# A change to a kernel

A Trainium2 kernel in Tile. Each change is traced through the code before it is run; then its result is given, and at the end why.

## The kernel

This version passes the check below.

~~~python
from contextlib import ExitStack
import concourse.bass as bass
import concourse.tile as tile
from concourse import mybir
from concourse.masks import make_identity
from concourse._compat import with_exitstack
F32 = mybir.dt.float32
F32R = mybir.dt.float32r
BF16 = mybir.dt.bfloat16
I32 = mybir.dt.int32
U16 = mybir.dt.uint16
AF = mybir.ActivationFunctionType
ALU = mybir.AluOpType
AX = mybir.AxisListType
P = 128
HEADS = 8
HD = 32
GROUP = 4
N_KINDS = 4
EPS = 1e-5
SLOPE = 0.2
NEG_INF = -9000000000000000.0
MASKED = -1e30
BY_BLOCKS = (0, 1, 4, 5)
def place_of(h):
    return (h // 2 % 2) * P + (h // 4) * 2 * HD + (h % 2) * HD
FLOOR = 1e28
def by_chunk(place):
    return place.rearrange("p (c n) -> p c n", n=P)
@with_exitstack
def gnn_kernel(
    ctx: ExitStack,
    tc: tile.TileContext,
    x: bass.AP,
    adj: bass.AP,
    wq: bass.AP,
    bq: bass.AP,
    wk: bass.AP,
    bk: bass.AP,
    wv: bass.AP,
    bv: bass.AP,
    wo: bass.AP,
    bo: bass.AP,
    a_0: bass.AP,
    a_1: bass.AP,
    a_2: bass.AP,
    a_3: bass.AP,
    out: bass.AP,
):
    nc = tc.nc
    B, N, D = x.shape
    NT = N // P
    NC = D // P
    SCALE = HD ** (-0.5)
    HALF = 512
    NB = P // HD
    LAG = NT + 1
    LEAD = NT + 1
    KEY_STEPS = (6, 9, 10, 13, 16, 20, 22, 24)
    KEPT = LAG + 1
    const = ctx.enter_context(tc.tile_pool(name="const", bufs=1))
    graph = ctx.enter_context(tc.tile_pool(name="graph", bufs=2))
    keys = ctx.enter_context(tc.tile_pool(name="keys", bufs=1))
    work = ctx.enter_context(tc.tile_pool(name="work", bufs=2))
    ptp = ctx.enter_context(tc.tile_pool(name="ptp", bufs=7))
    dram = ctx.enter_context(tc.tile_pool(name="dram", bufs=2, space=bass.MemoryType.DRAM))
    small = ctx.enter_context(tc.tile_pool(name="small", bufs=4))
    ps_s = ctx.enter_context(tc.tile_pool(name="ps_s", bufs=1, space=bass.MemoryType.PSUM))
    ps_tr = ctx.enter_context(tc.tile_pool(name="ps_tr", bufs=2, space=bass.MemoryType.PSUM))
    ps_acc = ctx.enter_context(tc.tile_pool(name="ps_acc", bufs=2, space=bass.MemoryType.PSUM))
    banks = [ps_acc.tile([P, 2, D], F32, tag=f"acc{i}", name=f"acc{i}", bufs=1) for i in range(2)]
    sums_place, brief, early, late = (banks[i // 2][:, i % 2, :] for i in range(4))
    sides = [ps_s.tile([P, N], F32, tag=f"s{i}", name=f"s{i}") for i in range(2)]
    ident = const.tile([P, P], F32, name="ident")
    make_identity(nc, ident)
    less_half = const.tile([P, 1], F32, name="less_half")
    nc.vector.memset(less_half, -0.5)
    bq_t = const.tile([P, NC], F32, name="bq_t")
    bk_t = const.tile([P, NC], F32, name="bk_t")
    a_t = const.tile([P, NC, N_KINDS], F32, name="a_t")
    bv_t = const.tile([P, D], F32, name="bv_t")
    bo_t = const.tile([P, D], F32, name="bo_t")
    def load_biases():
        with nc.allow_non_contiguous_dma(reason="a few hundred elements, once"):
            nc.sync.dma_start(out=bq_t, in_=bq.rearrange("(c p) -> p c", p=P))
            nc.sync.dma_start(out=bk_t, in_=bk.rearrange("(c p) -> p c", p=P))
            for k, a in enumerate((a_0, a_1, a_2, a_3)):
                nc.sync.dma_start(out=a_t[:, :, k], in_=a.rearrange("(c p) o -> p (c o)", p=P))
        for i in range(2):
            nc.sync.dma_start(
                out=bv_t[:, i * P : (i + 1) * P].rearrange("p (r d) -> p r d", r=2),
                in_=bv.rearrange("(r i d) -> i r d", i=2, r=2)[i].partition_broadcast(P),
            )
        nc.sync.dma_start(out=bo_t, in_=bo.partition_broadcast(P))
    weight_rows = {}
    def load_weights():
        for w, name in ((wk, "wkT"), (wq, "wqT"), (wv, "wvT"), (wo, "woT")):
            weight_rows[name] = work.tile([P, NC, D], F32, tag="p", name=f"{name}_rows", bufs=4)
            nc.sync.dma_start(out=weight_rows[name], in_=w.rearrange("(c p) f -> p c f", p=P))
    def transposed_weight(name):
        rows = weight_rows[name]
        wt = const.tile([P, NC, D], F32, name=name)
        tr = ps_tr.tile([P, 4, P], F32, tag="tr", name=f"{name}_tr")
        for fc in range(NC):
            for oc in range(NC):
                nc.tensor.transpose(tr[:, fc * NC + oc, :], rows[:, oc, fc * P : (fc + 1) * P], ident)
        if name == "wvT":
            for fc in range(NC):
                nc.vector.tensor_copy(
                    wt[:, fc].rearrange("p (i r d) -> p r i d", i=2, r=2),
                    tr[:, fc * NC : (fc + 1) * NC].rearrange("p r (i d) -> p r i d", i=2),
                )
        else:
            nc.vector.tensor_copy(wt.rearrange("p c f -> p (c f)"), tr.rearrange("p c f -> p (c f)"))
        return wt
    def norm_of(mv):
        g = nc.gpsimd
        n = mv.shape[1]
        def place(name, dtype=F32):
            if n <= 4:
                return small.tile([P, 4], dtype, tag=name, name=name)[:, :n]
            places.append(name)
            return many[:, len(places) * n - n : len(places) * n].bitcast(dtype)
        places = []
        if n > 4:
            many = work.tile([P, D], F32, tag="ot", name="many", bufs=1)
        ve = place("ve")
        g.tensor_scalar(ve, mv[:, :, 1], EPS, None, ALU.add)
        half = place("half")
        g.tensor_scalar(half, ve, -0.5, None, ALU.mult)
        first = place("first", I32)
        g.tensor_scalar(first, ve.bitcast(I32), -0.5, float(0x5F3759DF), ALU.mult, ALU.add)
        r = place("r")
        g.tensor_copy(r, first.bitcast(F32))
        for _ in range(3):
            sq = place("sq")
            g.tensor_tensor(sq, r, r, ALU.mult)
            g.tensor_tensor(sq, sq, half, ALU.mult)
            g.tensor_scalar(sq, sq, 1.5, None, ALU.add)
            g.tensor_tensor(r, r, sq, ALU.mult)
        shift = place("shift")
        g.tensor_tensor(shift, mv[:, :, 0], r, ALU.mult)
        g.tensor_scalar(shift, shift, -1.0, None, ALU.mult)
        return r, shift
    def stats_place(n):
        if n > 4:
            return work.tile([P, n, nc.vector.BN_AGGR_DIM], F32, tag="oT", name="mv", bufs=1)
        return small.tile([P, 4, nc.vector.BN_AGGR_DIM], F32, tag="mv", name="mv")[:, :n, :]
    def stats_of(xt, mv):
        st = small.tile([P, nc.vector.BN_STATS_DIM], F32, tag="bnst")
        nc.vector.bn_stats(out=st, in_=xt)
        nc.vector.bn_aggr(out=mv, in_=st)
    qds, kds, vs, keysets, weights = {}, {}, {}, {}, {}
    class Piece:
        def __init__(self, b, first, n=1):
            self.b, self.first, self.n = b, first, n
            self.cols = slice(first * P, (first + n) * P)
            self.projected, self.halved, self.again, self.queries = [], [], [], []
            self.tags = ("xin", "h0", "hT", "halves", "hTm") if n == 1 else ("pT", "pT", "qt", "p", "blocks")
        def buffer(self, i, shape, dtype=F32):
            tag = self.tags[i]
            if tag == "pT":
                return ptp.tile(shape, dtype, tag=tag, name=tag)
            bufs = {"p": 4, "blocks": 3, "halves": 4, "qt": 2, "xin": 2}.get(tag, 1)
            return work.tile(shape, dtype, tag=tag, name=tag, bufs=bufs)
        def load(self, queue=nc.gpsimd):
            self.x = self.buffer(0, [P, self.n, D])
            queue.dma_start(
                out=self.x, in_=x[self.b, self.cols, :].rearrange("(t p) d -> p t d", p=P)
            )
        def stats(self):
            mv = stats_place(self.n)
            for t in range(self.n):
                stats_of(self.x[:, t, :], mv[:, t, :])
            self.norm = norm_of(mv)
        def normed(self):
            r, shift = self.norm
            self.h = self.buffer(1, [P, self.n, D])
            for t in range(self.n):
                nc.scalar.activation(
                    self.h[:, t, :], self.x[:, t, :], AF.Relu,
                    bias=shift[:, t : t + 1], scale=r[:, t : t + 1],
                )
        def turn(self):
            self.hT = self.buffer(2, [P, NC, self.n * P])
            self.hTm = self.buffer(4, [P, NC, self.n * P])
            for c in range(NC):
                if self.n > 1:
                    tr = ps_tr.tile([P, self.n, P], F32, tag="tr", name="trn0")
                elif c == 0:
                    tr = by_chunk(late)
                for t in range(self.n):
                    nc.tensor.transpose(
                        tr[:, c if self.n == 1 else t, :], self.h[:, t, c * P : (c + 1) * P], ident
                    )
                if self.n > 1:
                    nc.scalar.copy(self.hT[:, c, :], tr.rearrange("p t n -> p (t n)"))
                    nc.vector.tensor_copy(
                        self.hTm[:, c, :].rearrange("p (t k b) -> p t k b", t=self.n, b=NB),
                        tr.rearrange("p t (b k) -> p t k b", b=NB),
                    )
            self.h_ps = tr
        def turned(self):
            nc.scalar.copy(self.hT, self.h_ps)
            nc.scalar.copy(
                self.hTm.rearrange("p c (k b) -> p c k b", b=NB),
                self.h_ps.rearrange("p c (b k) -> p c k b", b=NB),
            )
        def project(self, which, oc):
            wT, bias = ((weights["wkT"], bk_t), (weights["wqT"], bq_t))[which]
            b, w = self.b, self.n * P
            if b not in kds:
                kds[b] = dram.tile([NC, P, 2, 2, N], F32, tag="kd", name=f"kd_{b}")
            if b not in qds and which == 1:
                qds[b] = dram.tile([NT, NC, P, 2, 2, P], F32, tag="qd", name=f"qd_{b}")
            if self.n > 1:
                ps = ps_tr.tile([P, w], F32, tag="tr", name="proj")
            else:
                ps = (late, early)[which][:, oc * P : (oc + 1) * P]
            for fc in range(NC):
                nc.tensor.matmul(
                    ps,
                    lhsT=wT[:, fc, oc * P : (oc + 1) * P],
                    rhs=(self.hT, self.hTm)[which][:, fc, :],
                    start=(fc == 0),
                    stop=(fc == NC - 1),
                )
            self.projected.append((which, oc, ps, bias))
        def high(self):
            which, oc, ps, bias = self.projected.pop(0)
            halves = self.buffer(3, [P, 2 * self.n * P], F32R)
            order = "p (w t n) -> p w t n" if which == 0 else "p (t w n) -> p w t n"
            parts = halves.rearrange(order, w=2, n=P)
            ps = ps.rearrange("p (t n) -> p t n", n=P)
            nc.scalar.activation(parts[:, 0], ps, AF.Identity, bias=bias[:, oc : oc + 1])
            self.halved.append((which, oc, ps, bias, halves, parts))
        def split(self):
            which, oc, ps, bias, halves, parts = self.halved.pop(0)
            nc.vector.scalar_tensor_tensor(
                parts[:, 1], ps, bias[:, oc : oc + 1], parts[:, 0].bitcast(F32), ALU.add, ALU.subtract
            )
            halves = halves.bitcast(F32)
            if which == 0:
                self.write_keys(oc, halves, nc.sync, 0)
                if self.n > 1:
                    self.write_keys(oc, halves, nc.scalar, 1)
                self.again.append((oc, halves))
            elif self.n > 1:
                to = qds[self.b][self.first : self.first + self.n, oc]
                for twice in range(2):
                    (nc.sync, nc.scalar)[twice].dma_start(
                        out=to[:, :, twice].rearrange("t p w n -> p t (w n)"),
                        in_=halves.rearrange("p (t x) -> p t x", t=self.n),
                    )
            else:
                self.queries.append((oc, halves))
        def write_queries(self):
            for oc, halves in self.queries:
                nc.sync.dma_start(
                    out=qds[self.b][self.first, oc].rearrange("p u w n -> p u (w n)"),
                    in_=halves.unsqueeze(1).to_broadcast([P, 2, 2 * P]),
                )
        def write_keys(self, oc, halves, queue, twice):
            queue.dma_start(
                out=kds[self.b][oc, :, :, twice, self.cols],
                in_=halves.rearrange("p (w n) -> p w n", w=2),
            )
        def write_again(self):
            while self.again:
                oc, halves = self.again.pop(0)
                self.write_keys(oc, halves, nc.gpsimd, 1)
        def values(self):
            b = self.b
            if b not in vs:
                vs[b] = graph.tile([P, NT, D], F32, tag="v", name=f"v_{b}")
            for t in range(self.n):
                ps = late if self.n == 1 else ps_tr.tile([P, D], F32, tag="tr", name="vproj")
                self.vproj = ps
                for i, hT in enumerate((self.hTm, self.hT)):
                    for fc in range(NC):
                        nc.tensor.matmul(
                            ps[:, i * P : (i + 1) * P],
                            lhsT=hT[:, fc, t * P : (t + 1) * P],
                            rhs=weights["wvT"][:, fc, i * P : (i + 1) * P],
                            start=(fc == 0),
                            stop=(fc == NC - 1),
                        )
                if self.n > 1:
                    self.biased(t)
        def biased(self, t=0):
            nc.vector.tensor_tensor(vs[self.b][:, self.first + t, :], self.vproj, bv_t, ALU.add)
    def load_key(b, h):
        kt = keys.tile([P, N], F32R, tag=f"k{h}", name=f"k{h}_{b}")
        c, r = divmod(h, GROUP)
        (nc.sync, nc.gpsimd)[b > 0].dma_start(
            out=kt.bitcast(F32),
            in_=kds[b][c, r * HD : (r + 1) * HD].rearrange("d w u n -> (d w u) n"),
        )
        keysets.setdefault(b, {})[h] = kt
    def mixed(rows):
        return rows.rearrange("(b k) n -> k b n", b=NB)
    def in_order(rows):
        return rows.rearrange("(k b) n -> b k n", b=NB)
    def blocks_of(p):
        blocks = work.tile([P, NB, NT, HD], F32, tag="blocks", bufs=3)
        nc.vector.transpose(blocks.rearrange("p b j q -> p j b q"), p)
        return blocks.rearrange("p b j q -> p b (j q)")
    def placed(blocks, pT):
        for a in range(NB):
            nc.sync.dma_start(
                out=pT[:, a * NT * HD : (a + 1) * NT * HD], in_=blocks[a * HD : (a + 1) * HD]
            )
        return pT.rearrange("p (a j q) -> p j a q", a=NB, j=NT)
    h1s, x1ds, masks = {}, {}, {}
    h1T = const.tile([P, NC, N], F32, name="h1T")
    mirror = const.tile([P, NT // 2, NT // 2, P], F32, name="mirror")
    def mirrored(t, first, end):
        half = NT // 2
        if t >= half:
            return [mirror[:, first - t - 1 : end - t - 1, t - half, :]]
        places = []
        for j in range(first, min(end, half)):
            row, at = (half - 1, t) if j == half - 1 else (half - 2, t + j - 1)
            places.append(mirror[:, row, at : at + 1, :])
        if end > half:
            places.append(mirror[:, t, max(first, half) - half : end - half, :])
        return places
    def mirrored_block(t, j):
        return mirrored(t, j, j + 1)[0][:, 0, :]
    kinds_seen = const.tile([P, B * NT], F32, name="kinds_seen")
    class Attend:
        def __init__(self, b, t):
            self.b, self.t = b, t
            self.rows = slice(t * P, (t + 1) * P)
            self.probs, self.turned = {}, {}
        def load_queries(self):
            self.qt = work.tile([P, HEADS, P], F32R, tag="qt")
            q = qds[self.b][self.t].rearrange("c (r d) u w n -> (d u w) (c r) n", d=HD)
            nc.sync.dma_start(out=self.qt.bitcast(F32), in_=q)
        def load(self):
            self.adj = work.tile([P, N], I32, tag="adj", bufs=1)
            (nc.gpsimd if self.b + self.t else nc.sync).dma_start(
                out=self.adj, in_=mixed(adj[self.b, self.rows, :])
            )
        def load_nodes(self):
            self.xb = work.tile([P, D], F32, tag="xb", bufs=1)
            nc.gpsimd.dma_start(out=self.xb, in_=mixed(x[self.b, self.rows, :]))
        def mask(self):
            nc.gpsimd.tensor_scalar(self.neg, self.adj, 0.0, MASKED, ALU.is_equal, ALU.mult)
            self.sums = small.tile([P, HEADS], F32, tag="sums")
        def add_bias(self):
            nc.gpsimd.tensor_tensor(self.xb, self.xb, bo_t, ALU.add)
        def flag(self):
            i = self.b * NT + self.t
            self.neg = work.tile([P, N], BF16, tag="neg", bufs=KEPT)
            masks[self.b, self.t] = self.neg
            nc.scalar.activation(
                self.neg, self.adj, AF.Square, bias=less_half, accum_out=kinds_seen[:, i : i + 1]
            )
        def scores(self, h):
            self.ps = sides[h in (3, 5, 7)]
            for nh in range(N // HALF):
                cols = slice(nh * HALF, (nh + 1) * HALF)
                nc.tensor.matmul(
                    self.ps[:, cols],
                    lhsT=self.qt[:, h, :],
                    rhs=keysets[self.b][h][:, cols],
                    start=True,
                    stop=True,
                )
        def softmax_max(self, h):
            p = work.tile([P, N], F32, tag="p", bufs=4)
            nmx = small.tile([P, 1], F32, tag="nmx")
            nc.vector.tensor_tensor_reduce(
                out=p, in0=sides[h in (3, 5, 7)], in1=self.neg, scale=-SCALE, scalar=FLOOR,
                op0=ALU.add, op1=ALU.min, accum_out=nmx,
            )
            self.probs[h] = (p, nmx)
        def softmax_exp(self, h):
            p, nmx = self.probs[h]
            nc.scalar.activation(p, p, AF.Exp, bias=nmx, scale=-1.0, accum_out=self.sums[:, h : h + 1])
        def turn(self, h, half):
            if half == 0:
                self.turned[h] = ptp.tile([P, NT, P], F32, tag="pT", name="pT")
            turn_half(self.probs[h][0], self.turned[h], half)
        def turn_blocks(self, h):
            self.blocks = blocks_of(self.probs[h][0])
        def place_blocks(self, h):
            self.turned[h] = placed(self.blocks, ptp.tile([P, N], F32, tag="pT", name="pT"))
        def reciprocals(self):
            rec = small.tile([P, HEADS], F32, tag="rec")
            nc.vector.tensor_scalar(rec, self.sums, 1e-30, None, ALU.max)
            nc.vector.reciprocal(rec, rec)
            self.wide = work.tile([P, HEADS, HD], F32, tag="wide", bufs=1)
            nc.gpsimd.tensor_copy(self.wide, rec.unsqueeze(2).to_broadcast([P, HEADS, HD]))
        def turn_reciprocals(self):
            self.rec_ps = by_chunk(brief)
            for g in range(NC):
                heads = self.wide[:, g * GROUP : (g + 1) * GROUP, :]
                nc.tensor.transpose(self.rec_ps[:, g, :], heads.rearrange("p g d -> p (g d)"), ident)
        def turned_reciprocals(self):
            self.recT = work.tile([P, NC, P], F32, tag="recT", bufs=1)
            nc.scalar.copy(self.recT, self.rec_ps)
        def combine(self, g):
            for j in range(NT):
                for r in range(GROUP):
                    h = g * GROUP + r
                    nc.tensor.matmul(
                        sums_place[r * HD : (r + 1) * HD, g * P : (g + 1) * P],
                        lhsT=vs[self.b][:, j, place_of(h) : place_of(h) + HD],
                        rhs=self.turned[h][:, j],
                        start=(j == 0),
                        stop=(j == NT - 1),
                    )
        def combined(self):
            self.oT = work.tile([P, NC, P], F32, tag="oT", bufs=1)
            nc.vector.tensor_tensor(self.oT, by_chunk(sums_place), self.recT, ALU.mult)
        def output(self):
            self.y = late
            for g in range(NC):
                nc.tensor.matmul(
                    self.y, lhsT=self.oT[:, g, :], rhs=weights["woT"][:, g, :], start=(g == 0), stop=(g == NC - 1)
                )
        def residual(self):
            self.x1 = work.tile([P, D], F32, tag="x1", bufs=1)
            nc.vector.tensor_tensor(self.x1, self.y, self.xb, ALU.add)
        def keep(self):
            if self.t == 0:
                x1ds[self.b] = dram.tile([N, D], F32, tag=f"x1d{self.b}", name=f"x1d_{self.b}", bufs=1)
            nc.sync.dma_start(out=x1ds[self.b][self.rows, :], in_=self.x1)
        def normed(self):
            if self.t == 0:
                h1s[self.b] = graph.tile([P, NT, D], F32, tag="h1", name=f"h1_{self.b}")
            r, shift = self.norm
            nc.scalar.activation(
                h1s[self.b][:, self.t, :], self.x1, AF.Relu, bias=shift[:, 0:1], scale=r[:, 0:1]
            )
        def turn_normed(self):
            tr = by_chunk(early)
            for c in range(NC):
                nc.tensor.transpose(tr[:, c, :], h1s[self.b][:, self.t, c * P : (c + 1) * P], ident)
            self.h1_ps = tr
        def turned_normed(self):
            nc.scalar.copy(
                h1T[:, :, self.rows].rearrange("p c (b k) -> p c b k", b=NB),
                self.h1_ps.rearrange("p c (k b) -> p c b k", b=NB),
            )
    def norms(tile_0, piece):
        both = [(a, x) for a, x in ((tile_0, tile_0 and tile_0.x1), (piece, piece and piece.x[:, 0, :])) if a]
        if both:
            mv = stats_place(len(both))
            for i, (_, xt) in enumerate(both):
                stats_of(xt, mv[:, i, :])
            r, shift = norm_of(mv)
            for i, (a, _) in enumerate(both):
                a.norm = r[:, i : i + 1], shift[:, i : i + 1]
    def turn_half(p, pT, half, copy=nc.scalar.copy):
        tr = ps_tr.tile([P, 4, P], F32, tag="tr", name="trp")
        for j in range(4):
            jj = half * 4 + j
            nc.tensor.transpose(tr[:, j, :], p[:, jj * P : (jj + 1) * P], ident)
        copy(pT[:, half * 4 : half * 4 + 4, :], tr)
    class Edges:
        def __init__(self, b, t, last=False):
            self.b, self.t, self.last = b, t, last
            self.rows = slice(t * P, (t + 1) * P)
            self.side = sides[t % 2 if last else 1]
            self.tags = {"sel": ("p", 4), "pT1": ("pT", 7)} if last else {}
            if last and t % 2:
                self.tags |= {"ha": ("hT", 1), "x1b": ("x1", 1)}
        def buffer(self, tag, shape):
            tag, bufs = self.tags.get(tag, (tag, 1))
            return (ptp if tag in ("pT", "pT1") else work).tile(shape, F32, tag=tag, name=tag, bufs=bufs)
        def prepare(self):
            self.ha = self.buffer("ha", [P, NC, P])
            for c in range(NC):
                nc.gpsimd.tensor_scalar(
                    self.ha[:, c].rearrange("p (k b) -> p k b", b=NB),
                    h1T[:, c, self.rows].rearrange("p (b k) -> p k b", b=NB),
                    a_t[:, c, 0:1], 0.0, ALU.mult, ALU.add,
                )
        def score(self, nh):
            first, end = nh * NT // 2, (nh + 1) * NT // 2
            for j in range(first, min(end, self.t)):
                block = self.side[:, j * P : (j + 1) * P]
                nc.tensor.transpose(
                    block.rearrange("p (b k) -> p k b", b=NB), mirrored_block(j, self.t), ident
                )
            cols = slice(max(first, self.t) * P, end * P)
            if self.t < end:
                for c in range(NC):
                    nc.tensor.matmul(
                        self.side[:, cols],
                        lhsT=self.ha[:, c, :],
                        rhs=h1T[:, c, cols],
                        start=(c == 0),
                        stop=(c == NC - 1),
                    )
        def keep(self, nh):
            first, end = max(nh * NT // 2, self.t + 1), (nh + 1) * NT // 2
            for place in mirrored(self.t, first, end) if first < end else ():
                width = place.shape[1]
                blocks = self.side[:, first * P : (first + width) * P]
                nc.scalar.copy(
                    place.rearrange("p j (k b) -> p j k b", b=NB),
                    blocks.rearrange("p (j b k) -> p j k b", b=NB, k=HD),
                )
                first += width
        def softmax_max(self):
            self.sel = self.buffer("sel", [P, N])
            self.top = small.tile([P, 1], F32, tag="top")
            nc.vector.tensor_tensor_reduce(
                out=self.sel, in0=self.side, in1=masks[self.b, self.t], scale=-SLOPE, scalar=3e38,
                op0=ALU.add, op1=ALU.min, accum_out=self.top,
            )
        def leak(self):
            if self.last:
                self.nmx = small.tile([P, 1], F32, tag="nmx1")
                for to, y in ((self.nmx, self.top), (self.sel, self.sel)):
                    nc.vector.scalar_tensor_tensor(to, y, 1 / SLOPE, y, ALU.mult, ALU.min)
                return
            g = nc.gpsimd
            less = small.tile([P, 1], F32, tag="less1")
            g.tensor_scalar(less, self.top, 0.0, 1 / SLOPE - 1, ALU.min, ALU.mult)
            self.nmx = small.tile([P, 1], F32, tag="nmx1")
            g.tensor_tensor(self.nmx, self.top, less, ALU.add)
            part = N // 4
            for i in range(4):
                sel = self.sel[:, i * part : (i + 1) * part]
                less = work.tile([P, part], F32, tag="less", bufs=1)
                g.tensor_scalar(less, sel, 0.0, 1 / SLOPE - 1, ALU.min, ALU.mult)
                g.tensor_tensor(sel, sel, less, ALU.add)
        def softmax_exp(self):
            self.total = small.tile([P, 1], F32, tag="total")
            nc.scalar.activation(
                self.sel, self.sel, AF.Exp, bias=self.nmx, scale=-1.0, accum_out=self.total
            )
        def load_nodes(self):
            self.x1 = self.buffer("x1b", [P, D])
            nc.gpsimd.dma_start(out=self.x1, in_=x1ds[self.b][self.rows, :])
        def turn_blocks(self):
            self.blocks = blocks_of(self.sel)
        def place_blocks(self):
            self.pT = placed(self.blocks, self.buffer("pT1", [P, N]))
        def gather(self, half):
            for j in range(half * NT // 2, (half + 1) * NT // 2):
                for a in range(NB):
                    nc.tensor.matmul(
                        sums_place[a * HD : (a + 1) * HD, :], lhsT=self.pT[:, j, a], rhs=h1s[self.b][:, j, :],
                        start=(j == 0), stop=(j == NT - 1),
                    )
        def store(self):
            rec = small.tile([P, 1], F32, tag="rec1")
            nc.vector.reciprocal(rec, self.total)
            ot = work.tile([P, D], F32, tag="ot", bufs=1)
            nc.vector.scalar_tensor_tensor(ot, sums_place, rec, self.x1, ALU.mult, ALU.add)
            nc.sync.dma_start(out=mixed(out[self.b, self.rows, :]), in_=ot)
    def layer_1_of_kinds(b):
        h1 = graph.tile([P, NT, D], F32, tag="h1", name=f"h1g_{b}")
        for t in range(NT):
            rows = slice(t * P, (t + 1) * P)
            xt = work.tile([P, D], F32, tag="x1", bufs=1)
            nc.sync.dma_start(out=xt, in_=in_order(x1ds[b][rows, :]))
            mv = stats_place(1)
            stats_of(xt, mv[:, 0, :])
            r, shift = norm_of(mv)
            nc.scalar.activation(h1[:, t, :], xt, AF.Relu, bias=shift[:, 0:1], scale=r[:, 0:1])
            tr = by_chunk((early, brief)[t % 2])
            for c in range(NC):
                nc.tensor.transpose(tr[:, c, :], h1[:, t, c * P : (c + 1) * P], ident)
            nc.scalar.copy(h1T[:, :, rows], tr)
        for t in range(NT):
            rows = slice(t * P, (t + 1) * P)
            at = work.tile([P, N], I32, tag="adj", bufs=1)
            nc.sync.dma_start(out=at, in_=adj[b, rows, :])
            xt = work.tile([P, D], F32, tag="x1b", bufs=1)
            nc.sync.dma_start(out=xt, in_=in_order(x1ds[b][rows, :]))
            code = work.tile([P, N], BF16, tag="neg", bufs=KEPT)
            nc.gpsimd.tensor_scalar(code, at, 5.0, 0.0, ALU.min, ALU.max)
            sel = work.tile([P, N], F32, tag="sel", bufs=1)
            nc.vector.memset(sel, NEG_INF)
            for k in range(N_KINDS):
                ha = work.tile([P, NC, P], F32, tag="ha", bufs=1)
                for c in range(NC):
                    nc.gpsimd.tensor_scalar(
                        ha[:, c], h1T[:, c, rows], a_t[:, c, k : k + 1], 0.0, ALU.mult, ALU.add
                    )
                is_k = work.tile([P, N], U16, tag="neg", bufs=KEPT)
                nc.vector.tensor_scalar(is_k, code, float(k + 1), None, ALU.is_equal)
                e = sides[k % 2]
                for nh in range(N // HALF):
                    cols = slice(nh * HALF, (nh + 1) * HALF)
                    for c in range(NC):
                        nc.tensor.matmul(
                            e[:, cols], lhsT=ha[:, c, :], rhs=h1T[:, c, cols],
                            start=(c == 0), stop=(c == NC - 1),
                        )
                nc.vector.copy_predicated(sel, is_k, e)
            nc.vector.scalar_tensor_tensor(sel, sel, SLOPE, sel, ALU.mult, ALU.max)
            nmx = small.tile([P, 1], F32, tag="nmx1")
            nc.vector.tensor_reduce(nmx, sel, AX.X, ALU.max, negate=True)
            total = small.tile([P, 1], F32, tag="total")
            nc.scalar.activation(sel, sel, AF.Exp, bias=nmx, scale=1.0, accum_out=total)
            pT = ptp.tile([P, NT, P], F32, tag="pT1", name="pT1g", bufs=1)
            for half in range(2):
                turn_half(sel, pT, half)
            o = late
            for j in range(NT):
                nc.tensor.matmul(o, lhsT=pT[:, j, :], rhs=h1[:, j, :], start=(j == 0), stop=(j == NT - 1))
            rec = small.tile([P, 1], F32, tag="rec1")
            nc.vector.reciprocal(rec, total)
            ot = work.tile([P, D], F32, tag="ot", bufs=1)
            nc.vector.scalar_tensor_tensor(ot, o, rec, xt, ALU.mult, ALU.add)
            nc.sync.dma_start(out=out[b, rows, :], in_=ot)
    def attend_of(s):
        return Attend(*divmod(s, NT)) if 0 <= s < B * NT else None
    def edges_of(s):
        s -= LAG
        return Edges(*divmod(s, NT), s >= (B - 1) * NT) if 0 <= s < B * NT else None
    def piece_of(s):
        s += LEAD
        return Piece(*divmod(s, NT)) if s < B * NT else None
    with tc.manual_schedule():
        first = [Piece(0, 0, 4), Piece(0, 4, 4)]
        piece_was, piece_next = Piece(1, 0), piece_of(0)
        now, nxt = attend_of(0), attend_of(1)
        for piece in first:
            piece.load(nc.sync)
        load_weights()
        piece_was.load(nc.sync)
        now.load()
        load_biases()
        piece_next.load(nc.sync)
        mv = stats_place(NT)
        for piece in first:
            for t in range(piece.n):
                stats_of(piece.x[:, t, :], mv[:, piece.first + t, :])
        r, shift = norm_of(mv)
        for piece in first:
            piece.norm = tuple(a[:, piece.first : piece.first + piece.n] for a in (r, shift))
            piece.normed()
        for name in ("wkT", "wqT", "wvT", "woT"):
            weights[name] = transposed_weight(name)
        piece_was.stats()
        for piece in first:
            piece.turn()
        for which in range(2):
            for piece in first:
                for oc in range(NC):
                    piece.project(which, oc)
                    piece.high()
                    piece.split()
            if which == 0:
                for h in range(HEADS):
                    load_key(0, h)
        now.load_queries()
        piece_was.normed()
        now.flag()
        now.mask()
        nxt.load()
        for piece in first:
            piece.values()
        piece, edge, edge_was = piece_next, None, None
        piece.stats()
        piece_was.turn()
        piece_was.turned()
        for oc in range(NC):
            piece_was.project(0, oc)
            piece_was.high()
        gone = was = None
        for s in range(B * NT + 1):
            b, t = divmod(s, NT)
            def load_keys(h, end):
                if t == NT - 1 and b + 1 < B and 2 * h + end in KEY_STEPS:
                    load_key(b + 1, KEY_STEPS.index(2 * h + end))
                if t == 0 and 0 < b < B and 2 * (HEADS + h) + end in KEY_STEPS:
                    load_key(b, KEY_STEPS.index(2 * (HEADS + h) + end))
            nxt2, edge_nxt, piece_nxt = attend_of(s + 2), edges_of(s + 1), piece_of(s + 1)
            for h in range(HEADS):
                ending, eh = (now, h - 1) if h >= 1 else (was, HEADS - 1)
                turning, th = (now, h - 2) if h >= 2 else (was, HEADS + h - 2)
                load_keys(h, 0)
                if now:
                    now.scores(h)
                if h == 0 and piece_was:
                    piece_was.split()
                if h == 1 and piece_was:
                    piece_was.split()
                if h == 2 and edge:
                    edge.softmax_max()
                if h == 5:
                    if was:
                        was.residual()
                    norms(was, piece_nxt)
                if h == 6 and edge_was:
                    edge_was.gather(1)
                if h == 6 and piece_was:
                    piece_was.split()
                    piece_was.split()
                    piece_was.write_queries()
                if now:
                    now.softmax_max(h)
                if h == 6 and edge_was:
                    edge_was.store()
                if ending:
                    ending.softmax_exp(eh)
                if h == 1 and gone:
                    gone.turned_normed()
                if h in (1, 2) and edge:
                    edge.keep(h - 1)
                if h == 3:
                    if piece_was:
                        piece_was.project(1, 0)
                        piece_was.project(1, 1)
                    if was:
                        was.combine(1)
                    if piece_was:
                        piece_was.biased()
                    if was:
                        was.combined()
                if turning and th in BY_BLOCKS:
                    turning.turn_blocks(th)
                    turning.place_blocks(th)
                elif turning:
                    turning.turn(th, 0)
                    turning.turn(th, 1)
                if h == 0:
                    if piece_was:
                        piece_was.write_again()
                    if edge:
                        edge.score(0)
                    if gone:
                        gone.turn_normed()
                    if edge_was:
                        edge_was.turn_blocks()
                        edge_was.place_blocks()
                if h == 1:
                    if edge:
                        edge.score(1)
                    if was:
                        was.reciprocals()
                    if piece_nxt:
                        piece_nxt.load()
                    if piece_was:
                        piece_was.write_again()
                if h == 2:
                    if nxt:
                        nxt.flag()
                        nxt.mask()
                    if piece_was:
                        piece_was.values()
                    if was:
                        was.turn_reciprocals()
                        was.turned_reciprocals()
                        was.add_bias()
                    if edge_was:
                        edge_was.load_nodes()
                if h == 3:
                    if nxt:
                        nxt.load_queries()
                    if edge:
                        edge.leak()
                if h == 4:
                    if was:
                        was.output()
                    if piece:
                        piece.normed()
                    if edge_nxt:
                        edge_nxt.prepare()
                    if nxt2:
                        nxt2.load()
                if h == 5:
                    if edge_was:
                        edge_was.gather(0)
                    if piece:
                        piece.turn()
                    if piece_was:
                        piece_was.high()
                        piece_was.high()
                    if piece:
                        piece.turned()
                if h == 6:
                    if edge:
                        edge.softmax_exp()
                    if was:
                        was.keep()
                    if now:
                        now.load_nodes()
                    if piece:
                        piece.project(0, 0)
                        piece.project(0, 1)
                if h == 7:
                    if now:
                        now.combine(0)
                    if piece:
                        piece.high()
                        piece.high()
                    if was:
                        was.normed()
                load_keys(h, 1)
            gone, was, now, nxt = was, now, nxt, nxt2
            edge_was, edge = edge, edge_nxt
            piece_was, piece = piece, piece_nxt
        gone.turn_normed()
        gone.turned_normed()
        tiles = [edge_was, edge] + [edges_of(B * NT + LAG - NT + t) for t in range(1, NT)]
        for i in range(1, len(tiles) + 2):
            edge = tiles[i] if i < len(tiles) else None
            if edge:
                edge.score(0)
                edge.score(1)
            if i <= len(tiles):
                tiles[i - 1].turn_blocks()
                tiles[i - 1].place_blocks()
            if i >= 3:
                tiles[i - 3].store()
            if i >= 2:
                tiles[i - 2].load_nodes()
            if edge:
                edge.keep(0)
                edge.keep(1)
                edge.softmax_max()
                edge.leak()
                edge.softmax_exp()
            if i + 1 < len(tiles):
                tiles[i + 1].prepare()
            if i >= 2:
                tiles[i - 2].gather(0)
                tiles[i - 2].gather(1)
        tiles[-1].store()
        seen = small.tile([P, B], F32, tag="seen", bufs=1)
        nc.vector.tensor_reduce(seen, kinds_seen.rearrange("p (b t) -> p b t", t=NT), AX.X, ALU.max)
        turned = ps_tr.tile([B, P], F32, tag="tr", name="seenT")
        nc.tensor.transpose(turned, seen, ident)
        most = small.tile([B, 1], F32, tag="most", bufs=1)
        nc.vector.tensor_reduce(most, turned, AX.X, ALU.max)
        row = ps_tr.tile([1, B], F32, tag="tr", name="row")
        nc.tensor.transpose(row, most, ident[:B, :B])
        top = small.tile([1, B + 1], F32, tag="tops", bufs=1)
        nc.vector.tensor_copy(top[:, :B], row)
        nc.vector.tensor_reduce(top[:, B : B + 1], top[:, :B], AX.X, ALU.max)
        other = small.tile([1, B + 1], I32, tag="other", bufs=1)
        nc.vector.tensor_scalar(other, top, N / 4 + 1.0, None, ALU.is_gt)
    def found(i):
        return nc.values_load(
            other[0:1, i : i + 1], min_val=0, max_val=1,
            skip_runtime_bounds_check_because="the result of a comparison is 0 or 1",
        )
    with tc.If(found(B) > 0):
        for b in range(B):
            with tc.If(found(b) > 0):
                layer_1_of_kinds(b)
_INS = [
    "x", "adj",
    "L0_gnn_Wq", "L0_gnn_bq", "L0_gnn_Wk", "L0_gnn_bk", "L0_gnn_Wv", "L0_gnn_bv", "L0_gnn_Wo", "L0_gnn_bo",
    "L1_gnn_a_0", "L1_gnn_a_1", "L1_gnn_a_2", "L1_gnn_a_3",
]
def kernel(**inputs):
    import numpy as np
    import concourse.bacc as bacc
    from concourse.bass_utils import run_bass_kernel_spmd
    nc = bacc.Bacc("TRN2", target_bir_lowering=False, num_devices=1)
    arrays, args = {}, []
    for name in _INS:
        a = np.ascontiguousarray(inputs[name])
        arrays[f"in_{name}"] = a
        args.append(nc.dram_tensor(f"in_{name}", a.shape, mybir.dt.from_np(a.dtype), kind="ExternalInput").ap())
    shape = inputs["x"].shape
    args.append(nc.dram_tensor("out_0", shape, F32, kind="ExternalOutput").ap())
    with tile.TileContext(nc) as tc:
        gnn_kernel(tc, *args)
    r = run_bass_kernel_spmd(nc, [arrays], core_ids=[0])
    return r.results[0]["out_0"]
~~~

## The check

Each version is built for the chip and then run in the instruction-level simulator with its race detector on. The run must end, and the outputs must be finite and agree with the reference within bounds. A version can fail by a data race, a semaphore race, a deadlock, NaN or inf, wrong values, a read of memory that it has not written, or a refusal by the build. The simulator fills memory that was never written with NaN and refuses most reads of bytes that still belong to an earlier tile. Tile gives a tile its slot at its first write; tiles of one tag take their slots in the order in which the code first writes them, while other ready work may be reordered; a deadlock over slots is found when the kernel is built. The race detector takes semaphore waits and drains, with what follows from them, as order. Queue order serves between TensorE's matmuls and transposes, except in the row-tile case below; on another engine it does not order a compute instruction's write after an earlier compute instruction's read, whatever the distance. It also counts as data races, when nothing orders them, two engines on one PSUM bank and 32-partition quadrant, reads included; two matmuls from different row tiles of one tiling mode into one bank and quadrant; and two Pool instructions in which different Q7 cores both read or both write the same 16 partitions, the cores being counted from each operand's start partition. A wait on an engine's compute instruction covers its earlier compute instructions. Most reads of SBUF or PSUM bytes last written under another tensor's name are refused, padding included.

## Change 1, to the kernel above

~~~diff
--- before.py
+++ after.py
@@ -161,7 +161,7 @@
             tag = self.tags[i]
             if tag == "pT":
                 return ptp.tile(shape, dtype, tag=tag, name=tag)
-            bufs = {"p": 4, "blocks": 3, "halves": 4, "qt": 2, "xin": 2}.get(tag, 1)
+            bufs = {"p": 4, "blocks": 3, "halves": 2 if self.n == 1 else 4, "qt": 2, "xin": 2}.get(tag, 1)
             return work.tile(shape, dtype, tag=tag, name=tag, bufs=bufs)
         def load(self, queue=nc.gpsimd):
             self.x = self.buffer(0, [P, self.n, D])
@@ -254,6 +254,22 @@
                     )
             else:
                 self.queries.append((oc, halves))
+        def raised(self, which):
+            self.full = work.tile([P, NC, P], F32, tag="full", name="full", bufs=1)
+            for _ in range(NC):
+                _, oc, ps, bias = self.projected.pop(0)
+                nc.scalar.activation(self.full[:, oc], ps, AF.Identity, bias=bias[:, oc : oc + 1])
+        def halve(self, which):
+            halves = self.buffer(3, [P, NC, 2, P], F32R)
+            nc.gpsimd.tensor_copy(halves[:, :, 0], self.full)
+            nc.gpsimd.tensor_tensor(halves[:, :, 1], self.full, halves[:, :, 0].bitcast(F32), ALU.subtract)
+            places = [(oc, halves[:, oc].bitcast(F32).rearrange("p w n -> p (w n)")) for oc in range(NC)]
+            if which == 0:
+                for oc, place in places:
+                    self.write_keys(oc, place, nc.sync, 0)
+                self.again = places
+            else:
+                self.queries = places
         def write_queries(self):
             for oc, halves in self.queries:
                 nc.sync.dma_start(
@@ -358,7 +374,7 @@
                 self.neg, self.adj, AF.Square, bias=less_half, accum_out=kinds_seen[:, i : i + 1]
             )
         def scores(self, h):
-            self.ps = sides[h in (3, 5, 7)]
+            self.ps = sides[h in (4, 6)]
             for nh in range(N // HALF):
                 cols = slice(nh * HALF, (nh + 1) * HALF)
                 nc.tensor.matmul(
@@ -372,7 +388,7 @@
             p = work.tile([P, N], F32, tag="p", bufs=4)
             nmx = small.tile([P, 1], F32, tag="nmx")
             nc.vector.tensor_tensor_reduce(
-                out=p, in0=sides[h in (3, 5, 7)], in1=self.neg, scale=-SCALE, scalar=FLOOR,
+                out=p, in0=sides[h in (4, 6)], in1=self.neg, scale=-SCALE, scalar=FLOOR,
                 op0=ALU.add, op1=ALU.min, accum_out=nmx,
             )
             self.probs[h] = (p, nmx)
@@ -436,7 +452,7 @@
                 h1s[self.b][:, self.t, :], self.x1, AF.Relu, bias=shift[:, 0:1], scale=r[:, 0:1]
             )
         def turn_normed(self):
-            tr = by_chunk(early)
+            tr = by_chunk(brief)
             for c in range(NC):
                 nc.tensor.transpose(tr[:, c, :], h1s[self.b][:, self.t, c * P : (c + 1) * P], ident)
             self.h1_ps = tr
@@ -513,23 +529,20 @@
                 out=self.sel, in0=self.side, in1=masks[self.b, self.t], scale=-SLOPE, scalar=3e38,
                 op0=ALU.add, op1=ALU.min, accum_out=self.top,
             )
+        def bend(self):
+            if not self.last:
+                self.less = work.tile([P, N], F32, tag="blocks", name="less", bufs=3)
+                nc.scalar.activation(self.less, self.sel, AF.Relu, scale=1 - 1 / SLOPE)
         def leak(self):
+            self.nmx = small.tile([P, 1], F32, tag="nmx1")
             if self.last:
-                self.nmx = small.tile([P, 1], F32, tag="nmx1")
                 for to, y in ((self.nmx, self.top), (self.sel, self.sel)):
                     nc.vector.scalar_tensor_tensor(to, y, 1 / SLOPE, y, ALU.mult, ALU.min)
-                return
-            g = nc.gpsimd
-            less = small.tile([P, 1], F32, tag="less1")
-            g.tensor_scalar(less, self.top, 0.0, 1 / SLOPE - 1, ALU.min, ALU.mult)
-            self.nmx = small.tile([P, 1], F32, tag="nmx1")
-            g.tensor_tensor(self.nmx, self.top, less, ALU.add)
-            part = N // 4
-            for i in range(4):
-                sel = self.sel[:, i * part : (i + 1) * part]
-                less = work.tile([P, part], F32, tag="less", bufs=1)
-                g.tensor_scalar(less, sel, 0.0, 1 / SLOPE - 1, ALU.min, ALU.mult)
-                g.tensor_tensor(sel, sel, less, ALU.add)
+            else:
+                less = small.tile([P, 1], F32, tag="less1")
+                nc.gpsimd.tensor_scalar(less, self.top, 0.0, 1 / SLOPE - 1, ALU.min, ALU.mult)
+                nc.gpsimd.tensor_tensor(self.nmx, self.top, less, ALU.add)
+                nc.gpsimd.tensor_tensor(self.sel, self.sel, self.less, ALU.subtract)
         def softmax_exp(self):
             self.total = small.tile([P, 1], F32, tag="total")
             nc.scalar.activation(
@@ -666,7 +679,7 @@
         piece_was.turned()
         for oc in range(NC):
             piece_was.project(0, oc)
-            piece_was.high()
+        piece_was.raised(0)
         gone = was = None
         for s in range(B * NT + 1):
             b, t = divmod(s, NT)
@@ -683,10 +696,8 @@
                 if now:
                     now.scores(h)
                 if h == 0 and piece_was:
-                    piece_was.split()
-                if h == 1 and piece_was:
-                    piece_was.split()
-                if h == 2 and edge:
+                    piece_was.halve(0)
+                if h == 3 and edge:
                     edge.softmax_max()
                 if h == 5:
                     if was:
@@ -695,23 +706,21 @@
                 if h == 6 and edge_was:
                     edge_was.gather(1)
                 if h == 6 and piece_was:
-                    piece_was.split()
-                    piece_was.split()
                     piece_was.write_queries()
                 if now:
                     now.softmax_max(h)
                 if h == 6 and edge_was:
                     edge_was.store()
+                if h == 1 and edge:
+                    edge.keep(0)
+                if h == 2 and gone:
+                    gone.turned_normed()
                 if ending:
                     ending.softmax_exp(eh)
-                if h == 1 and gone:
-                    gone.turned_normed()
-                if h in (1, 2) and edge:
-                    edge.keep(h - 1)
+                if h == 3 and edge:
+                    edge.bend()
+                    edge.keep(1)
                 if h == 3:
-                    if piece_was:
-                        piece_was.project(1, 0)
-                        piece_was.project(1, 1)
                     if was:
                         was.combine(1)
                     if piece_was:
@@ -730,13 +739,16 @@
                     if edge:
                         edge.score(0)
                     if gone:
-                        gone.turn_normed()
+                        gone.normed()
                     if edge_was:
                         edge_was.turn_blocks()
                         edge_was.place_blocks()
                 if h == 1:
-                    if edge:
-                        edge.score(1)
+                    if gone:
+                        gone.turn_normed()
+                    if piece_was:
+                        piece_was.project(1, 0)
+                        piece_was.project(1, 1)
                     if was:
                         was.reciprocals()
                     if piece_nxt:
@@ -744,9 +756,8 @@
                     if piece_was:
                         piece_was.write_again()
                 if h == 2:
-                    if nxt:
-                        nxt.flag()
-                        nxt.mask()
+                    if edge:
+                        edge.score(1)
                     if piece_was:
                         piece_was.values()
                     if was:
@@ -760,9 +771,15 @@
                         nxt.load_queries()
                     if edge:
                         edge.leak()
+                    if nxt:
+                        nxt.flag()
+                        nxt.mask()
                 if h == 4:
                     if was:
                         was.output()
+                    if piece_was:
+                        piece_was.raised(1)
+                        piece_was.halve(1)
                     if piece:
                         piece.normed()
                     if edge_nxt:
@@ -774,9 +791,6 @@
                         edge_was.gather(0)
                     if piece:
                         piece.turn()
-                    if piece_was:
-                        piece_was.high()
-                        piece_was.high()
                     if piece:
                         piece.turned()
                 if h == 6:
@@ -793,14 +807,12 @@
                     if now:
                         now.combine(0)
                     if piece:
-                        piece.high()
-                        piece.high()
-                    if was:
-                        was.normed()
+                        piece.raised(0)
                 load_keys(h, 1)
             gone, was, now, nxt = was, now, nxt, nxt2
             edge_was, edge = edge, edge_nxt
             piece_was, piece = piece, piece_nxt
+        gone.normed()
         gone.turn_normed()
         gone.turned_normed()
         tiles = [edge_was, edge] + [edges_of(B * NT + LAG - NT + t) for t in range(1, NT)]
@@ -820,6 +832,7 @@
                 edge.keep(0)
                 edge.keep(1)
                 edge.softmax_max()
+                edge.bend()
                 edge.leak()
                 edge.softmax_exp()
             if i + 1 < len(tiles):
~~~

### Trace

1. The hunks in order.
 - `buffer`: tag `halves` for n == 1 gets 2 slots instead of 4.
 - New `raised` (ACT, PSUM to tag `full`, 1 slot) and `halve` (Pool, `full` to `halves` [P, 2, 2, 128] F32R).
 - `scores` and `softmax_max`: side 1 for h in (4, 6), side 0 otherwise.
 - `turn_normed`: place `brief` instead of `early`.
 - `Edges.bend` is new: ACT Relu into tag `blocks`. `leak` subtracts it on Pool, and tag `less` goes.
 - Before the loop: `raised(0)` replaces two `high()`.
 - Loop: `halve(0)` at h=0, edge `softmax_max` at h=3, `keep(0)` at h=1, `turned_normed` at h=2, `bend`/`keep(1)` at h=3, `gone.normed` at h=0, `turn_normed` and `project(1,*)` at h=1, `score(1)` at h=2, `flag`/`mask` at h=3, `raised(1)`/`halve(1)` at h=4, `raised(0)` at h=7.
 - Tail: `gone.normed()` and `edge.bend()` added.

2. Tag `halves`. Pieces with n = 4 take `tags[3] == "p"`, so only n = 1 uses the tag and its bufs is uniformly 2. One tile is 2·2·128·4 = 2048 B. Two of these equal the old four of 1024 B. `full` adds 1024 B and the removed `less` [P, 256] frees 1024 B, so no growth.

3. Do the lists match? At h=6 `project(0,0)`, `project(0,1)` fill `projected`; `raised(0)` at h=7 pops both. In the next trip `project(1,*)` at h=1 refills it and `raised(1)` at h=4 pops both. Before the loop the same holds for Piece(1,0). Order on `full`: written h=7, read by `halve(0)` h=0, written h=4, read h=4. One slot suffices. The large pieces still use `high`/`split`, which remain.

4. Layouts. `halves[:, oc]` as "p w n -> p (w n)" is 256 contiguous elements, high part first. `write_keys` splits it w=2, and `write_queries` expects `w n` under a broadcast u. Both agree with the old order for one tile. `again = places` is drained by `write_again` at h=0, and `queries` by h=6. `qds[b]` is created in `project(1,0)`, earlier.

5. Is `halve` legal on Pool? Its operands are `full` and `halves`, both SBUF; PSUM is read only by ACT. All start at partition 0, so every Q7 core keeps its own 16 partitions. The read of `halves[:, :, 0]` after the Pool write is an ordinary tracked dependency in one tile. The high part is written as F32R by `tensor_copy`, where ACT did it before; the low part is `full` minus that. If the copy rounds as an F32R output does, the pair is unchanged. The Trainium skill does not say how Pool converts to F32R. Were it not to round, the low part would be zero and precision would drop; this is a residual risk on unprinted behaviour.

6. Slots of `halves`: `halve(0)` at trip s, `halve(1)` at h=4, `halve(0)` at s+1. The third needs the first's slot, whose sync and gpsimd DMAs were emitted at h=0 of trip s. No cycle.

7. PSUM `brief` and `sums_place` share a bank. Could the moved transposes clear bits of an open group? `gather(0)` at h=5 leaves a group open until `gather(1)` at h=6. Between them PE does `piece.turn` into `late` (other bank) and scores in side 1. `turn_normed` is at h=1 and `turn_reciprocals` at h=2, after `combine(0)` closed at h=7 and before `combine(1)` at h=3. By the Trainium skill's PSUM page a first matmul clears bits, not data, so the g=0 columns survive. ACT reads `brief` through `turned_normed` in the early part of h=2, ahead of `turn_reciprocals` later in that h. It closes.

8. `early`: projections from h=1 to the read at h=4, with no other writer in the loop now. `late`: `raised(0)` at h=7, `values` at h=2, `biased` h=3, `output` h=4, `residual` early in h=5, `turn` h=5, `turned` h=5, projection h=6. Every read precedes the next write in program order, and Tile orders the engines by bank.

9. Side 1. `score(0)` h=0, `keep(0)` h=1, `score(1)` h=2, `softmax_max` and `keep(1)` h=3, then head scores at h=4. Heads 0 to 3 use side 0. Head 6's maximum at h=6 ends before the next `score(0)`. Does the mirror keep its order? It was `keep(0)`, `score(1)`, `keep(1)`, and it still is.

10. `h1T` readiness. For b=0 the first edge (t=0) runs at s=9, where `gone` is tile 7. `score(0)` needs columns 0..511, tiles 0 to 3, done. `score(1)` at h=2 needs tile 7; `turned_normed` stands earlier in h=2. Overwrites: at s=10 `gone` is tile 8 and replaces column block 0, while edge t=1 reads blocks from 1 up and its `ha` was prepared at s=9. A middle trip, s=13, replaces block 3 with edge t=4. Closed.

11. Masks. KEPT is LAG + 1 = 10. At trip s, `flag` makes tile s+1 and needs the slot of s−9, whose last reader is `edge.softmax_max`. At h=2 that reader would come after the allocation; the diff places `flag` late in h=3, after the reader early in h=3. `adj` has one slot, and `nxt2.load` remains at h=4.

12. `gone.normed`. `x1` has one slot, written by `residual` at h=5 and read at h=0 of the next trip, before the next `residual`. `r` and `shift` have 4 slots, one use a trip. `h1s[2]` first writes at s=18, h=0; the last gather of b=0 is s=17, h=6. After s = B·NT, `gone` is the final tile, and `gone.normed()` precedes its transposes.

13. `blocks`, 3 slots: edge_was at h=0, th=0 at h=2, `less` early in h=3, th=1 at h=3 reuses the first, th=4 reuses the second, th=5 at h=7 reuses that of `less`, released by `leak` at h=3. Each release is emitted before the claim.

14. Value of `bend`: scale 1 − 5 = −4. For y < 0, relu(−4y) = −4y and y − (−4y) = 5y, as before. For y ≥ 0 it is 0. Masked entries are large positive, so 0, with no overflow. `nmx` keeps its old formula. For `last` tiles `bend` does nothing and `leak` takes the DVE branch.

15. Keys of batch 1 load from s=7, h=3; the final piece's keys go out at s=7, h=0, both copies. `write_queries` at h=6 follows `halve(1)` at h=4.

16. No fault surfaced. The riskiest accesses are the `neg` slot reuse, closed by `softmax_max` standing before `flag` in h=3, and Pool's F32R copy, which rests on ordinary output conversion. The forecast is a pass.

Verdict before the run: it passes the check (chance of passing: 80 in 100).

### Result

The version passed the check. It also gave the right result on a Trainium2 chip.

## Why change 1 passed

A near version read memory that it had not written, or went out of bounds:

~~~text
RuntimeError: Attempt to read data for sbuf tensor h1T_100 (id: 13) accessed memory that's partially uninitialized
~~~

From that version to this one:

~~~diff
--- before.py
+++ after.py
@@ -453,5 +453,5 @@
             )
         def turn_normed(self):
-            tr = by_chunk(early)
+            tr = by_chunk(brief)
             for c in range(NC):
                 nc.tensor.transpose(tr[:, c, :], h1s[self.b][:, self.t, c * P : (c + 1) * P], ident)
@@ -698,5 +698,5 @@
                 if h == 0 and piece_was:
                     piece_was.halve(0)
-                if h == 2 and edge:
+                if h == 3 and edge:
                     edge.softmax_max()
                 if h == 5:
@@ -712,11 +712,11 @@
                 if h == 6 and edge_was:
                     edge_was.store()
-                if ending:
-                    ending.softmax_exp(eh)
                 if h == 1 and edge:
                     edge.keep(0)
                 if h == 2 and gone:
                     gone.turned_normed()
-                if h == 2 and edge:
+                if ending:
+                    ending.softmax_exp(eh)
+                if h == 3 and edge:
                     edge.bend()
                     edge.keep(1)
@@ -747,6 +747,7 @@
                     if gone:
                         gone.turn_normed()
-                    if edge:
-                        edge.score(1)
+                    if piece_was:
+                        piece_was.project(1, 0)
+                        piece_was.project(1, 1)
                     if was:
                         was.reciprocals()
@@ -756,21 +757,20 @@
                         piece_was.write_again()
                 if h == 2:
+                    if edge:
+                        edge.score(1)
                     if piece_was:
                         piece_was.values()
                     if was:
                         was.turn_reciprocals()
-                    if piece_was:
-                        piece_was.project(1, 0)
-                        piece_was.project(1, 1)
-                    if was:
                         was.turned_reciprocals()
                         was.add_bias()
                     if edge_was:
                         edge_was.load_nodes()
-                    if edge:
-                        edge.leak()
                 if h == 3:
                     if nxt:
                         nxt.load_queries()
+                    if edge:
+                        edge.leak()
+                    if nxt:
                         nxt.flag()
                         nxt.mask()
~~~

The place most easily broken is the first edge tile's second half of scores. `LAG = NT + 1` is 9, so `Edges(0, 0)` is `edge` at s = 9, when `gone` is tile 7. `score(1)` there multiplies `h1T[:, c, 512:1024]`, and columns 896 to 1023 get their first bytes from `gone.turned_normed()` in that same trip. The parent ran `turned_normed` early in h == 1, ahead of `score(1)` in that head's later block. This change moves `turned_normed` to h == 2, and `score(1)` moves with it, to the later h == 2 block. The write is therefore emitted first, and Tile makes the matmul wait for it.

The near version had `turned_normed` at h == 2 but left `edge.score(1)` at h == 1, right after `gone.turn_normed()`, which fills only PSUM. Its run stopped on `h1T_100`, "partially uninitialized", which fits block 7 alone missing. The rule comes from the message and the check: a read must follow a write of those bytes in the traced code, since Tile cannot make a read wait for a write traced later. With at least three batches, so that the loop reaches s = 17, the same early read there would have found tile 7's old block instead of tile 15's (not run).

`score(0)` at h == 0 is safe: it needs blocks 0 to 3, written in earlier trips.

The trace in hindsight. The forecast was right. Step 10 decided it: it placed tile 7's `turned_normed` "earlier in h=2" than `score(1)`, exactly what the near version lacks. Step 16 named the `neg` slot and Pool's F32R copy as riskiest, though the near run points at step 10's access. Step 5 rested on a guess about how Pool writes F32R; the passing check and the right chip result settle that the outputs stay within bounds. Step 12's `h1s[2]` assumes at least three batches, and B is not printed. Steps 7, 11 and 13 recount correctly: `brief` is read before `turn_reciprocals` rewrites it, mask s − 9 is read before `flag` claims its slot, and six `blocks` claims a trip rotate over three slots.

To carry over. When a software-pipelined stage that fills a persistent buffer moves to a later step, check the first consumer's trip, where the newest block has no older contents, and confirm that every read of that block is still emitted after the write.
